# Start-up phase rebalanced: layer-norm work shared between the scalar and vector engines, early degree counts, and the order of the first chunk's matmuls

A Trainium2 kernel in raw Bass, reviewed for correctness before it was run.

## The reference

~~~python
import numpy as np
import jax
import jax.numpy as jnp
def _softmax(x, axis=-1):
    return jax.nn.softmax(x, axis=axis)
def _gelu(x):
    return jax.nn.gelu(x, approximate=True)
def _silu(x):
    return jax.nn.silu(x)
def _sigmoid(x):
    return jax.nn.sigmoid(x)
def _layernorm(x, axis=-1, eps=1e-05):
    m = jnp.mean(x, axis=axis, keepdims=True)
    v = jnp.var(x, axis=axis, keepdims=True)
    return (x - m) / jnp.sqrt(v + eps)
def _scatter_add(tgt, idx, src, axis=0):
    return tgt.at[idx].add(src)
def _segment_sum(src, seg, n):
    return jax.ops.segment_sum(src, seg, n)
kernel_name = 'mk_adj_preln_d1_adj_r2_907318'
def setup_inputs(seed: int=0):
    np.random.seed(seed)
    _w = jnp.asarray
    def _rec_inputs():
        import jax
        import jax.numpy as jnp
        _gk = jax.random.key(seed)
        x = -0.0002928 + 1 * jax.random.normal(jax.random.fold_in(_gk, 1), (8192, 256), jnp.float32)
        _w = (1.0 + jnp.arange(8192, dtype=jnp.float32)) ** (-0.5)
        _w = _w / _w.mean()
        _pij = jnp.clip(0.000244141 * _w[:, None] * _w[None, :], 0.0, 1.0)
        _a = jax.random.uniform(jax.random.fold_in(_gk, 2), (8192, 8192)) < _pij
        adj = _a.astype(jnp.int32)
        return (x, adj)
    x, adj = _rec_inputs()
    def _L0_gnn_setup():
        import jax, jax.numpy as jnp
        import numpy as np
        N, D_IN, D_OUT = (4096, 256, 256)
        key = jax.random.key(seed)
        ks = jax.random.split(key, 8)
        scale_in = 1.0 / np.sqrt(D_IN)
        scale_cat = 1.0 / np.sqrt(2 * D_OUT)
        return {'x': jax.random.normal(ks[0], (N, D_IN), dtype=jnp.float32), 'adj': jax.random.randint(ks[1], (N, N), 0, 2, dtype=jnp.int32), 'W_self': jax.random.uniform(ks[2], (D_IN, D_OUT), jnp.float32, -scale_in, scale_in), 'b_self': jax.random.uniform(ks[3], (D_OUT,), jnp.float32, -scale_in, scale_in), 'W_nb': jax.random.uniform(ks[4], (D_IN, D_OUT), jnp.float32, -scale_in, scale_in), 'b_nb': jax.random.uniform(ks[5], (D_OUT,), jnp.float32, -scale_in, scale_in), 'W_comb': jax.random.uniform(ks[6], (2 * D_OUT, D_OUT), jnp.float32, -scale_cat, scale_cat), 'b_comb': jax.random.uniform(ks[7], (D_OUT,), jnp.float32, -scale_cat, scale_cat)}
    _L0_gnn_all = _L0_gnn_setup()
    _L0_gnn_in = {k: v for k, v in _L0_gnn_all.items() if k in ('W_self', 'b_self', 'W_nb', 'b_nb', 'W_comb', 'b_comb')}
    del _L0_gnn_all
    return {'x': x, 'adj': adj, 'L0_gnn_W_self': _L0_gnn_in['W_self'], 'L0_gnn_b_self': _L0_gnn_in['b_self'], 'L0_gnn_W_nb': _L0_gnn_in['W_nb'], 'L0_gnn_b_nb': _L0_gnn_in['b_nb'], 'L0_gnn_W_comb': _L0_gnn_in['W_comb'], 'L0_gnn_b_comb': _L0_gnn_in['b_comb']}
def reference(x, adj, L0_gnn_W_self, L0_gnn_b_self, L0_gnn_W_nb, L0_gnn_b_nb, L0_gnn_W_comb, L0_gnn_b_comb):
    import jax
    import jax.numpy as jnp
    def _L0_gnn_ref(x, adj, W_self, b_self, W_nb, b_nb, W_comb, b_comb):
        import jax, jax.numpy as jnp
        import numpy as np
        N, D_IN, D_OUT = (4096, 256, 256)
        mask = (adj > 0).astype(x.dtype)
        deg = jnp.sum(mask, axis=1, keepdims=True)
        agg = mask @ x / jnp.maximum(deg, 1.0)
        self_f = x @ W_self + b_self
        nb_f = agg @ W_nb + b_nb
        combined = jnp.concatenate([self_f, nb_f], axis=-1)
        out = combined @ W_comb + b_comb
        return jax.nn.relu(out)
    h = jnp.maximum(_layernorm(x, axis=-1), 0.0)
    x = x + _L0_gnn_ref(h, adj, L0_gnn_W_self, L0_gnn_b_self, L0_gnn_W_nb, L0_gnn_b_nb, L0_gnn_W_comb, L0_gnn_b_comb)
    return x
_drawn_inputs = setup_inputs
def setup_inputs(seed=0):
    import zlib
    import numpy as np
    out = dict(_drawn_inputs(seed))
    spreads = {}
    factors = {'L0_gnn_b_self': 5.996, 'L0_gnn_b_nb': 5.291, 'L0_gnn_b_comb': 3.152}
    for name, (base, spread) in spreads.items():
        noise = np.random.default_rng([zlib.crc32(name.encode()), seed]).standard_normal(out[name].shape)
        drawn = base * np.exp(spread * noise) if base else spread * noise
        out[name] = jnp.asarray(drawn.astype(out[name].dtype))
    for name, factor in factors.items():
        out[name] = (out[name] * factor).astype(out[name].dtype)
    return out
~~~

## The kernel before

This version passed the check below.

~~~python
from contextlib import ExitStack
import concourse.bass as bass
from concourse import mybir
F32 = mybir.dt.float32
F16 = mybir.dt.float16
FP8 = mybir.dt.float8e4
I32 = mybir.dt.int32
U32 = mybir.dt.uint32
U8 = mybir.dt.uint8
ALU = mybir.AluOpType
ACT = mybir.ActivationFunctionType
P = 128
QUAD = 4
LANE = P // QUAD
SUB = 4
SCALE = 2.0 ** 11
ONE_BYTE = 64
EDGE = 2.0
EPS = 1e-5
STAGES = 4
MASKS = 8
XRING = 8
DONE = 16
GROUPS_OF_PAIR = [[0], [1], [2, 3], [4], [5], [6, 7], [], []]
FIRST_GROUPS = sum(map(len, GROUPS_OF_PAIR))
NORM_ON_VECTOR = (5, 11)
LOW_ON_VECTOR = (5, 9, 11, 13, 15)
COUNTS_BEFORE = {4: 0, 6: 1, 12: 2, 14: 3}
def up_to(e, some):
    return sum(i <= e for i in some)
def graph_layer(nc, x, adj, w_self, b_self, w_nb, b_nb, w_comb, b_comb, out):
    N, D = x.shape
    HALVES = D // P
    SPAN = N // QUAD
    WORDS = SPAN // SUB
    CHUNKS = SPAN // (LANE * SUB)
    ROWS = N // CHUNKS
    GROUPS = ROWS // LANE
    TILES = N // P
    PAIRS = (CHUNKS - 2) // 2
    assert D == 2 * P and ROWS == 512 and GROUPS == 16 and CHUNKS % 2 == 0
    assert GROUPS % STAGES == 0 and GROUPS % MASKS == 0 and CHUNKS % XRING == 0
    adj_v = adj.rearrange("(a c l s) (b f) -> a c l s b f", a=QUAD, c=CHUNKS, l=LANE, s=SUB, b=QUAD)
    x_v = x.rearrange("(a c l s) d -> a c l (s d)", a=QUAD, c=CHUNKS, l=LANE, s=SUB)
    out_v = out.rearrange("(a c l s) d -> a c l (s d)", a=QUAD, c=CHUNKS, l=LANE, s=SUB)
    with ExitStack() as ctx:
        def sb(name, shape, dt):
            return ctx.enter_context(nc.sbuf_tensor(name, shape, dt))
        def sem(name):
            return ctx.enter_context(nc.semaphore(name))
        mask_t = sb("mask_t", [P, 2, CHUNKS, GROUPS, LANE], U32)
        h16 = sb("h16", [P, 2, TILES, D], F16)
        stage = sb("stage", [P, STAGES, SPAN], I32)
        mask = sb("mask", [P, MASKS, SPAN], U8)
        counted = sb("counted", [P, 2, SPAN], U8)
        x_again = sb("x_again", [P, 2, SUB, D], F32)
        sum_t = sb("sum_t", [P, HALVES, ROWS], F32)
        h_t = sb("h_t", [P, HALVES, ROWS], F32)
        w1 = sb("w1", [P, HALVES, D], F32)
        w2 = sb("w2", [P, HALVES, D], F32)
        c_row = sb("c_row", [P, D], F32)
        ident16 = sb("ident16", [P, P], F16)
        fold = sb("fold", [P, QUAD, P], F16)
        layer = sb("layer", [P, 2, D], F32)
        deg_part = sb("deg_part", [P, 2, GROUPS], F32)
        deg16 = sb("deg16", [P, GROUPS], F16)
        deg = sb("deg", [P, SUB], F32)
        rdeg = sb("rdeg", [P, SUB], F32)
        spare = mask_t[:, 1, :, :, :].rearrange("p c g l -> p (c g l)").bitcast(F32)
        cursor = [0]
        def early(n):
            cursor[0] += n
            assert cursor[0] <= CHUNKS * ROWS
            return spare[:, cursor[0] - n:cursor[0]]
        x_ring = [early(SUB * D).rearrange("p (s d) -> p s d", s=SUB) for _ in range(XRING - 4)]
        x_ring += [x_again[:, n, :, :] for n in range(2)]
        x_ring += [t[:, :, :].rearrange("p h r -> p (h r)").rearrange("p (s d) -> p s d", s=SUB) for t in (sum_t, h_t)]
        ws = early(HALVES * D).rearrange("p (h n) -> p h n", h=HALVES)
        wn = early(HALVES * D).rearrange("p (h n) -> p h n", h=HALVES)
        wc = early(2 * HALVES * D).rearrange("p (h n) -> p h n", h=2 * HALVES)
        ws_t = early(HALVES * D).rearrange("p (m k) -> p m k", m=HALVES)
        wn_t = early(HALVES * D).rearrange("p (m k) -> p m k", m=HALVES)
        ident = early(P)
        ones = early(P)
        b_cols = early(2 * HALVES)
        b_wide = early(2 * HALVES * P).rearrange("p (h m) -> p h m", h=2 * HALVES)
        bc_row = layer[:, 0, :]
        few = sb("few", [P, 512], F32)
        taken = [0]
        def small(n):
            taken[0] += n
            return few[:, taken[0] - n:taken[0]]
        stats = small(2 * SUB * 6).rearrange("p (e s k) -> p e s k", e=2, s=SUB)
        mean_var = small(CHUNKS * SUB * 2).rearrange("p (e s k) -> p e s k", e=CHUNKS, s=SUB)
        var_s = small(2 * SUB).rearrange("p (e s) -> p e s", e=2)
        rstd = small(CHUNKS * SUB).rearrange("p (e s) -> p e s", e=CHUNKS)
        shift = small(CHUNKS * SUB).rearrange("p (e s) -> p e s", e=CHUNKS)
        power = small(2 * SUB).rearrange("p (e s) -> p e s", e=2)
        banks = [ctx.enter_context(nc.psum_tensor(f"bank{n}", [P, ROWS], F32)) for n in range(8)]
        sum_ps = [banks[0:2], banks[2:4]]
        h_ps = banks[4:6]
        out_ps = [b[:, :].rearrange("p (w n) -> p w n", w=2) for b in banks[6:8]]
        last_ps = out_ps + [b[:, :].rearrange("p (w n) -> p w n", w=2) for b in h_ps]
        self_c = mask_t[:, 0, 0:SUB * D // ROWS, :, :].rearrange("p c g l -> p (c g l)").bitcast(F32)
        stage_full = [sem(f"stage_full{n}") for n in range(STAGES)]
        masked = sem("masked")
        transposed = sem("transposed")
        counted_rows = sem("counted_rows")
        x_full = [sem(f"x_full{n}") for n in range(XRING)]
        stats_done = sem("stats_done")
        aggr_done = sem("aggr_done")
        var_ready = sem("var_ready")
        rstd_ready = sem("rstd_ready")
        normed = sem("normed")
        clipped = sem("clipped")
        high_ready = sem("high_ready")
        shift_ready = sem("shift_ready")
        low_pool = sem("low_pool")
        low_dve = sem("low_dve")
        w_loaded = sem("w_loaded")
        zeroed = sem("zeroed")
        ident_ready = sem("ident_ready")
        fold_ready = sem("fold_ready")
        wide_ready = sem("wide_ready")
        w_turned = sem("w_turned")
        wt_ready = sem("wt_ready")
        w_product = sem("w_product")
        w_ready = sem("w_ready")
        main_done = sem("main_done")
        sum_copied = sem("sum_copied")
        sum_copied_dve = sem("sum_copied_dve")
        self_last = sem("self_last")
        self_ready = sem("self_ready")
        h_turned = sem("h_turned")
        h_copied = sem("h_copied")
        deg16_ready = sem("deg16_ready")
        deg_summed = sem("deg_summed")
        deg_clamped = sem("deg_clamped")
        rdeg_ready = sem("rdeg_ready")
        projected = sem("projected")
        out_read = sem("out_read")
        added = sem("added")
        x_again_full = [sem(f"x_again_full{n}") for n in range(2)]
        out_ready = sem("out_ready")
        stored = sem("stored")
        block = ctx.enter_context(nc.Block())
        def mask_words(n_slot):
            return mask[:, n_slot, :].bitcast(U32)
        def wait_lows(eng, e):
            by_vector = up_to(e, LOW_ON_VECTOR)
            by_pool = e + 1 - by_vector
            eng.wait_ge(low_pool, by_pool)
            if by_vector:
                eng.wait_ge(low_dve, by_vector)
        @block.sync
        def _(sp):
            def load_group(s, g):
                sub, a = divmod(g, QUAD)
                for q in range(QUAD):
                    sp.dma_start(stage[LANE * q:LANE * (q + 1), g % STAGES, :],
                                 adj_v[a, s, :, sub, q, :]).then_inc(stage_full[g % STAGES], DONE)
            def load_x(dst, s, q, signal):
                sp.dma_start(dst[LANE * q:LANE * (q + 1), :], x_v[q, s, :, :]).then_inc(signal, DONE)
            for e in range(CHUNKS):
                if e >= XRING:
                    wait_lows(sp, e - XRING)
                for q in range(QUAD):
                    load_x(x_ring[e % XRING].rearrange("p s d -> p (s d)"), e, q, x_full[e % XRING])
                if e == 3:
                    for dst, w in ((wc, w_comb), (ws, w_self), (wn, w_nb)):
                        sp.dma_start(dst, w.rearrange("(h p) n -> p h n", p=P)).then_inc(w_loaded, DONE)
                    sp.dma_start(bc_row, b_comb.rearrange("(a n) -> a n", a=1).partition_broadcast(P)
                                 ).then_inc(w_loaded, DONE)
                    for n, b in enumerate((b_self, b_nb)):
                        sp.dma_start(b_cols[:, n * HALVES:(n + 1) * HALVES], b.rearrange("(h p) -> p h", p=P),
                                     allow_slow_non_contiguous=True).then_inc(w_loaded, DONE)
                for g in GROUPS_OF_PAIR[e // 2] if e % 2 else []:
                    if g >= STAGES:
                        sp.wait_ge(masked, g - STAGES + 1)
                    load_group(0, g)
            def load_chunk(s, g0, g1):
                for g in range(g0, g1):
                    sp.wait_ge(masked, s * GROUPS + (g - STAGES + 1))
                    load_group(s, g)
            def reload_x(s, parity, first=False):
                if not first:
                    sp.wait_ge(stored, (s - 1) * (QUAD * DONE))
                for q in range(QUAD):
                    load_x(x_again[:, parity, :, :].rearrange("p s d -> p (s d)"), s, q, x_again_full[parity])
            def store(s, parity, sub0=0, subs=SUB):
                sp.wait_ge(out_ready, s * SUB + (sub0 + subs))
                for q in range(QUAD):
                    sp.dma_start(out_v[q, s, :, sub0 * D:(sub0 + subs) * D],
                                 x_again[LANE * q:LANE * (q + 1), parity, sub0:sub0 + subs, :]
                                 .rearrange("p s d -> p (s d)")).then_inc(stored, DONE)
            load_chunk(0, FIRST_GROUPS, GROUPS)
            load_chunk(1, 0, 4)
            wait_lows(sp, CHUNKS - 1)
            reload_x(0, 0, first=True)
            load_chunk(1, 4, 8)
            reload_x(1, 1, first=True)
            load_chunk(1, 8, GROUPS)
            with sp.Fori(0, PAIRS) as k:
                for par in range(2):
                    s = k * 2 + (2 + par)
                    load_chunk(s, 0, GROUPS)
                    store(k * 2 + par, par)
                    reload_x(k * 2 + (2 + par), par)
            store(CHUNKS - 2, 0)
            store(CHUNKS - 1, 1, 0, SUB // 2)
            store(CHUNKS - 1, 1, SUB // 2, SUB // 2)
            sp.wait_ge(stored, (CHUNKS + 1) * QUAD * DONE)
        @block.gpsimd
        def _(pool):
            pool.memset(ident, 0.0).then_inc(zeroed, 1)
            pool.memset(ones, 1.0).then_inc(zeroed, 1)
            pool.memset(power, -0.5).then_inc(zeroed, 1)
            pool.memset(fold[:, :, :], 0.0).then_inc(zeroed, 1)
            pool.wait_ge(zeroed, 4)
            pool.affine_select(out=ident, in_=ident, compare_op=ALU.not_equal, fill=1.0, base=0,
                               pattern=[[-1, P]], channel_multiplier=1).then_inc(ident_ready, 1)
            def rstd_of(pair):
                two = slice(2 * pair, 2 * pair + 2)
                pool.wait_ge(aggr_done, 2 * SUB * (pair + 1))
                pool.tensor_scalar(var_s, mean_var[:, two, :, 1], EPS, SCALE ** -2,
                                   ALU.add, ALU.mult).then_inc(var_ready, 1)
                pool.wait_ge(var_ready, pair + 1)
                pool.tensor_tensor(rstd[:, two, :], var_s, power, ALU.pow).then_inc(rstd_ready, 1)
            def remainder(e):
                pool.wait_ge(high_ready, e + 1)
                tiles = slice(SUB * e, SUB * (e + 1))
                pool.tensor_tensor(h16[:, 1, tiles, :], x_ring[e % XRING], h16[:, 0, tiles, :],
                                   ALU.subtract).then_inc(low_pool, 1)
            for pair in range(CHUNKS // 2 + 2):
                if 2 * pair < CHUNKS:
                    rstd_of(pair)
                for e in (2 * pair - 4, 2 * pair - 3):
                    if e >= 0 and e not in LOW_ON_VECTOR:
                        remainder(e)
        @block.scalar
        def _(act):
            def count(s, g, parity):
                act.wait_ge(masked, s * GROUPS + (g + 1))
                if not (isinstance(s, int) and s == 0 and g < 2):
                    act.wait_ge(counted_rows, s * GROUPS + (g - 1))
                act.activation(counted[:, g % 2, :], mask[:, g % MASKS, :], ACT.Copy,
                               accum_out=deg_part[:, parity, g:g + 1]).then_inc(counted_rows, 1)
            for e in range(CHUNKS):
                t = x_ring[e % XRING]
                if e in COUNTS_BEFORE:
                    count(0, COUNTS_BEFORE[e], 0)
                if e in NORM_ON_VECTOR:
                    act.wait_ge(normed, up_to(e, NORM_ON_VECTOR) * SUB)
                else:
                    act.wait_ge(shift_ready, e // 2 + 1)
                    for sub in range(SUB):
                        act.activation(t[:, sub, :], t[:, sub, :], ACT.Relu, bias=shift[:, e, sub:sub + 1],
                                       scale=rstd[:, e, sub:sub + 1]).then_inc(clipped, 1)
                    act.wait_ge(clipped, (e + 1 - up_to(e, NORM_ON_VECTOR)) * SUB)
                act.activation(h16[:, 0, SUB * e:SUB * (e + 1), :], t, ACT.Relu).then_inc(high_ready, 1)
                if e == 0:
                    act.wait_ge(w_loaded, 6 * DONE)
                    act.wait_ge(zeroed, 4)
                    for j in range(2 * HALVES):
                        act.activation(b_wide[:, j, :], ones, ACT.Copy, scale=b_cols[:, j:j + 1]).then_inc(wide_ready, 1)
                if e == 1:
                    act.wait_ge(w_turned, 1)
                    act.activation(ws_t.rearrange("p m k -> p (m k)"), banks[4][:, :], ACT.Copy).then_inc(wt_ready, 1)
                    act.activation(wn_t.rearrange("p m k -> p (m k)"), banks[5][:, :], ACT.Copy).then_inc(wt_ready, 1)
            act.wait_ge(w_product, 1)
            act.activation(w1[:, :, :].rearrange("p h n -> p (h n)"), banks[6][:, :], ACT.Copy).then_inc(w_ready, 1)
            act.activation(w2[:, :, :].rearrange("p h n -> p (h n)"), banks[7][:, :], ACT.Copy).then_inc(w_ready, 1)
            for g in range(len(COUNTS_BEFORE), GROUPS):
                count(0, g, 0)
            def chunk_counts(s, parity, g0=0, g1=GROUPS, wait=False):
                if wait:
                    act.wait_ge(deg16_ready, s - 1)
                for g in range(g0, g1):
                    count(s, g, parity)
            def drain_h(s):
                act.wait_ge(h_turned, s + 1)
                for half in range(HALVES):
                    act.activation(h_t[:, half, :], h_ps[half][:, :], ACT.Copy).then_inc(h_copied, 1)
            def drain_sum(s, parity, halves=range(HALVES)):
                act.wait_ge(main_done, s + 1)
                for half in halves:
                    act.activation(sum_t[:, half, :], sum_ps[parity][half][:, :], ACT.Copy).then_inc(sum_copied, 1)
            def drain(s, parity, first=False):
                if first:
                    wait_lows(act, CHUNKS - 1)
                else:
                    act.wait_ge(projected, s * SUB)
                drain_sum(s, parity)
                drain_h(s)
            chunk_counts(1, 1, 0, 4)
            drain(0, 0, first=True)
            chunk_counts(1, 1, 4)
            chunk_counts(2, 0, 0, 9, wait=True)
            drain(1, 1)
            chunk_counts(2, 0, 9)
            chunk_counts(3, 1, wait=True)
            with act.Fori(1, PAIRS) as k:
                for par in range(2):
                    drain(k * 2 + par, par)
                    chunk_counts(k * 2 + (2 + par), par, wait=True)
            drain(CHUNKS - 2, 0)
            act.wait_ge(projected, (CHUNKS - 1) * SUB)
            drain_h(CHUNKS - 1)
            drain_sum(CHUNKS - 1, 1, [0])
        @block.tensor
        def _(pe):
            pe.wait_ge(w_loaded, 6 * DONE)
            pe.wait_ge(ident_ready, 2)
            for w, bank in ((ws, banks[4]), (wn, banks[5])):
                for m in range(HALVES):
                    for kk in range(HALVES):
                        at = m * D + kk * P
                        mm = pe.transpose(bank[:, at:at + P], w[:, kk, m * P:(m + 1) * P], ident)
            mm.then_inc(w_turned, 1)
            pe.wait_ge(wt_ready, 2)
            for n, (w_t, bank) in enumerate(((ws_t, banks[6]), (wn_t, banks[7]))):
                for kk in range(HALVES):
                    for m in range(HALVES):
                        pe.matmul(bank[:, kk * D:(kk + 1) * D], w_t[:, m, kk * P:(kk + 1) * P],
                                  wc[:, n * HALVES + m, :], start=(m == 0), stop=(m == HALVES - 1))
            pe.wait_ge(wide_ready, 2 * HALVES)
            for m in range(2 * HALVES):
                mm = pe.matmul(banks[3][:, 0:D], b_wide[:, m, :], wc[:, m, :],
                               start=(m == 0), stop=(m == 2 * HALVES - 1))
            mm.then_inc(w_product, 1)
            def sum_step(parity, e, sub, rows=slice(0, ROWS)):
                words = mask_t[:, parity, e, :, :].rearrange("p g l -> p (g l)").bitcast(FP8)
                rhs = words.rearrange("p (i s) -> p i s", s=SUB)[:, rows, sub]
                for half in range(HALVES):
                    for part in range(2):
                        mm = pe.matmul(sum_ps[parity][half][:, rows],
                                       h16[:, part, SUB * e + sub, half * P:(half + 1) * P], rhs,
                                       start=(rows.start == 0 and e == 0 and sub == 0 and part == 0),
                                       stop=(rows.stop == ROWS and e == CHUNKS - 1 and sub == SUB - 1 and part == 1))
                return mm
            def turn_h(s, first=False):
                if not first:
                    pe.wait_ge(h_copied, s * HALVES)
                for half in range(HALVES):
                    for sub in range(SUB):
                        for part in range(2):
                            lhs = h16[:, part, bass.ds(s * SUB + sub, 1), half * P:(half + 1) * P]
                            mm = pe.matmul(h_ps[half][:, sub * P:(sub + 1) * P],
                                           lhs.rearrange("p o d -> p (o d)"), ident16[:, :],
                                           start=(part == 0), stop=(part == 1))
                mm.then_inc(h_turned, 1)
            def sum_degrees(s, bank, first=False):
                if first:
                    pe.wait_ge(fold_ready, QUAD * QUAD)
                pe.wait_ge(deg16_ready, s + 1)
                for a in range(QUAD):
                    mm = pe.matmul(bank[:, 0:SUB], fold[:, a, :], deg16[:, a:GROUPS:QUAD],
                                   start=(a == 0), stop=(a == QUAD - 1))
                mm.then_inc(deg_summed, 1)
            def project(s, sub, first=False):
                if sub == 0:
                    pe.wait_ge(h_copied, s * HALVES + HALVES)
                if not (first and sub < 2):
                    pe.wait_ge(out_read, s * SUB + (sub - 1))
                rows = slice(sub * P, (sub + 1) * P)
                for n, (src, w) in enumerate(((h_t, w1), (sum_t, w2))):
                    for half in range(HALVES):
                        mm = pe.matmul(out_ps[sub % 2][:, n, :], src[:, half, rows], w[:, half, :],
                                       start=(half == 0), stop=(half == HALVES - 1))
                mm.then_inc(projected, 1)
            def chunk(s, parity, before, parts=1, projections=(11, 19, 27, 35), first=False):
                if first:
                    pe.wait_ge(w_ready, 3)
                else:
                    pe.wait_ge(rdeg_ready, s - 1)
                if parts == 1:
                    pe.wait_ge(transposed, s * GROUPS + GROUPS)
                turn_h(before, first)
                for part in range(parts):
                    if parts > 1:
                        pe.wait_ge(transposed, s * GROUPS + (part + 1) * (GROUPS // parts))
                    rows = slice(part * (ROWS // parts), (part + 1) * (ROWS // parts))
                    for tile in range(TILES):
                        mm = sum_step(parity, tile // SUB, tile % SUB, rows)
                        at, rest = divmod(part * TILES + tile, parts)
                        if rest:
                            continue
                        if at == 7:
                            pe.wait_ge(sum_copied, before * HALVES + HALVES)
                            sum_degrees(before, sum_ps[1 - parity][0], first)
                        if at in projections:
                            project(before, projections.index(at), first)
                        if s is last:
                            ahead_of_last(at)
                mm.then_inc(main_done, 1)
            last = CHUNKS - 1
            def project_last(sub, n, src, w):
                for half in range(HALVES):
                    mm = pe.matmul(last_ps[sub][:, n, :], src[:, half, sub * P:(sub + 1) * P], w[:, half, :],
                                   start=(half == 0), stop=(half == HALVES - 1))
                return mm
            def ahead_of_last(at):
                if at == 40:
                    turn_h(last)
                if at == 48:
                    sum_degrees(last, sum_ps[(last - 1) % 2][0])
                if at == 52:
                    pe.wait_ge(h_copied, (last + 1) * HALVES)
                    pe.wait_ge(out_read, last * SUB)
                    for sub in range(SUB):
                        mm = project_last(sub, 0, h_t, w1)
                    mm.then_inc(self_last, 1)
            QUARTER = GROUPS // 4
            def quarter(n, e):
                for sub in range(SUB):
                    mm = sum_step(0, e, sub, slice(n * P, (n + 1) * P))
                return mm
            pe.wait_ge(transposed, QUARTER)
            for e in range(CHUNKS):
                wait_lows(pe, e)
                quarter(0, e)
                if e == CHUNKS - 4:
                    pe.wait_ge(transposed, 2 * QUARTER)
                if e >= CHUNKS - 4:
                    for n in range(4):
                        quarter(1, (e - (CHUNKS - 4)) * 4 + n)
            for n in range(2, 4):
                pe.wait_ge(transposed, (n + 1) * QUARTER)
                for e in range(CHUNKS):
                    mm = quarter(n, e)
            mm.then_inc(main_done, 1)
            chunk(1, 1, 0, parts=4, first=True)
            chunk(2, 0, 1, parts=2, projections=(9, 11, 13, 15))
            with pe.Fori(1, PAIRS) as k:
                for par in (1, 0):
                    chunk(k * 2 + (2 - par), par, k * 2 + (1 - par))
            chunk(last, last % 2, last - 1)
            pe.wait_ge(sum_copied, (last + 1) * HALVES - 1)
            pe.wait_ge(sum_copied_dve, 1)
            for sub in range(SUB):
                project_last(sub, 1, sum_t, w2).then_inc(projected, 1)
        @block.vector
        def _(dve):
            def form_mask(s, g):
                dve.wait_ge(stage_full[g % STAGES],
                            (s * (GROUPS // STAGES) + (g // STAGES + 1)) * (QUAD * DONE))
                if not (isinstance(s, int) and s == 0 and g < MASKS):
                    dve.wait_ge(counted_rows, s * GROUPS + (g - MASKS + 1))
                    dve.wait_ge(transposed, s * GROUPS + (g - MASKS + 1))
                dve.tensor_scalar(mask[:, g % MASKS, :], stage[:, g % STAGES, :], 0.0, float(ONE_BYTE),
                                  ALU.is_gt, ALU.mult).then_inc(masked, 1)
            def turn_mask(s, g, parity):
                dve.wait_ge(masked, s * GROUPS + (g + 1))
                src = mask_words(g % MASKS).rearrange("p (c l) -> p c l", l=LANE)
                dve.transpose(mask_t[:, parity, :, g, :], src).then_inc(transposed, 1)
            def stats_of(e):
                dve.wait_ge(x_full[e % XRING], (e // XRING + 1) * QUAD * DONE)
                for sub in range(SUB):
                    dve.bn_stats(stats[:, e % 2, sub, :], x_ring[e % XRING][:, sub, :]).then_inc(stats_done, 1)
                dve.wait_ge(stats_done, (e + 1) * SUB)
                for sub in range(SUB):
                    dve.bn_aggr(mean_var[:, e, sub, :], stats[:, e % 2, sub, :]).then_inc(aggr_done, 1)
            def normalise(pair):
                dve.wait_ge(rstd_ready, pair + 1)
                dve.scalar_tensor_tensor(shift[:, 2 * pair:2 * pair + 2, :], mean_var[:, 2 * pair:2 * pair + 2, :, 0], -1.0,
                                         rstd[:, 2 * pair:2 * pair + 2, :], ALU.mult, ALU.mult).then_inc(shift_ready, 1)
                for e in (2 * pair, 2 * pair + 1):
                    for sub in range(SUB if e in NORM_ON_VECTOR else 0):
                        t = x_ring[e % XRING][:, sub, :]
                        dve.tensor_scalar(t, t, mean_var[:, e, sub, 0:1], rstd[:, e, sub:sub + 1],
                                          ALU.subtract, ALU.mult).then_inc(normed, 1)
            def remainder(e):
                dve.wait_ge(high_ready, e + 1)
                tiles = slice(SUB * e, SUB * (e + 1))
                flat = "p s d -> p (s d)"
                dve.scalar_tensor_tensor(h16[:, 1, tiles, :].rearrange(flat), x_ring[e % XRING].rearrange(flat), 0.0,
                                         h16[:, 0, tiles, :].rearrange(flat), ALU.max, ALU.subtract
                                         ).then_inc(low_dve, 1)
            def pack(s, parity, first=False):
                dve.wait_ge(counted_rows, s * GROUPS + GROUPS)
                if not first:
                    dve.wait_ge(deg_summed, s)
                dve.tensor_scalar(deg16[:, :], deg_part[:, parity, :], 1.0 / ONE_BYTE, None, ALU.mult).then_inc(deg16_ready, 1)
            def invert_degrees(s, bank):
                dve.wait_ge(deg_summed, s + 1)
                dve.tensor_scalar(deg[:, :], bank[:, 0:SUB], 1.0, EDGE * SCALE, ALU.max, ALU.mult
                                  ).then_inc(deg_clamped, 1)
                dve.wait_ge(deg_clamped, s + 1)
                dve.reciprocal(rdeg[:, :], deg[:, :]).then_inc(rdeg_ready, 1)
            def finish(pair, parity, sub):
                s = pair * 2 + parity
                dve.wait_ge(projected, s * SUB + (sub + 1))
                if sub == 0:
                    dve.wait_ge(rdeg_ready, s + 1)
                    dve.wait_ge(x_again_full[parity], (pair + 1) * (QUAD * DONE))
                y = layer[:, sub % 2, :]
                xa = x_again[:, parity, sub, :]
                dve.scalar_tensor_tensor(y, out_ps[sub % 2][:, 1, :], rdeg[:, sub:sub + 1], c_row[:, :],
                                         ALU.mult, ALU.add).then_inc(added, 1)
                dve.wait_ge(added, s * SUB + (sub + 1))
                dve.scalar_tensor_tensor(y, out_ps[sub % 2][:, 0, :], 1.0 / SCALE, y,
                                         ALU.mult, ALU.add).then_inc(out_read, 1)
                dve.wait_ge(out_read, s * SUB + (sub + 1))
                dve.scalar_tensor_tensor(xa, y, 0.0, xa, ALU.max, ALU.add).then_inc(out_ready, 1)
            dve.wait_ge(ident_ready, 1)
            dve.tensor_copy(ident16[:, :], ident).then_inc(ident_ready, 1)
            for q in range(QUAD):
                rows = slice(LANE * q, LANE * (q + 1))
                for a in range(QUAD):
                    dve.tensor_copy(fold[rows, a, LANE * a:LANE * (a + 1)], ident[rows, rows]
                                    ).then_inc(fold_ready, 1)
            for pair in range(CHUNKS // 2 + 2):
                groups = GROUPS_OF_PAIR[pair] if 2 * pair < CHUNKS else []
                if 2 * pair < CHUNKS:
                    stats_of(2 * pair)
                if 1 <= pair <= CHUNKS // 2:
                    normalise(pair - 1)
                if 2 * pair < CHUNKS:
                    stats_of(2 * pair + 1)
                for g in groups:
                    form_mask(0, g)
                for g in groups:
                    turn_mask(0, g, 0)
                for e in (2 * pair - 4, 2 * pair - 3):
                    if e >= 0 and e in LOW_ON_VECTOR:
                        remainder(e)
            for g in range(FIRST_GROUPS, GROUPS):
                form_mask(0, g)
                turn_mask(0, g, 0)
            dve.wait_ge(w_product, 1)
            dve.tensor_tensor(c_row[:, :], banks[3][:, 0:D], bc_row, ALU.add).then_inc(w_ready, 1)
            for g in range(GROUPS):
                form_mask(1, g)
                if g == 0:
                    wait_lows(dve, CHUNKS - 1)
                    dve.wait_ge(w_ready, 3)
                else:
                    turn_mask(1, g - 1, 1)
                if g == 5:
                    pack(0, 0, first=True)
                if g == 6:
                    invert_degrees(0, sum_ps[0][0])
                if g in (8, 10, 12, 14):
                    finish(0, 0, (g - 8) // 2)
            turn_mask(1, GROUPS - 1, 1)
            for g in range(GROUPS):
                form_mask(2, g)
                if g == 0:
                    dve.wait_ge(main_done, 1)
                else:
                    turn_mask(2, g - 1, 0)
                if g == 7:
                    pack(1, 1)
                if g == 11:
                    invert_degrees(1, sum_ps[1][0])
                if g >= 12:
                    finish(0, 1, g - 12)
            turn_mask(2, GROUPS - 1, 0)
            for g in range(GROUPS):
                form_mask(3, g)
                if g == 0:
                    dve.wait_ge(main_done, 2)
                else:
                    turn_mask(3, g - 1, 1)
                if g == 3:
                    pack(2, 0)
            turn_mask(3, GROUPS - 1, 1)
            with dve.Fori(2, PAIRS + 1) as k:
                for par in range(2):
                    s = k * 2 + par
                    for g in range(GROUPS):
                        form_mask(s, g)
                        if g == 0:
                            dve.wait_ge(main_done, s - 1)
                        else:
                            turn_mask(s, g - 1, par)
                        if g == 3:
                            invert_degrees(s - 2, sum_ps[par][0])
                            pack(s - 1, 1 - par)
                        if g in (5, 7, 9, 11):
                            finish(k - 1, par, (g - 5) // 2)
                    turn_mask(s, GROUPS - 1, par)
            last = CHUNKS - 1
            invert_degrees(last - 1, sum_ps[0][0])
            pack(last, 1)
            for sub in range(SUB):
                finish(last // 2, 0, sub)
            invert_degrees(last, sum_ps[0][0])
            dve.wait_ge(self_last, 1)
            dve.wait_ge(main_done, last)
            for sub in range(SUB):
                dve.scalar_tensor_tensor(self_c[:, sub * D:(sub + 1) * D], last_ps[sub][:, 0, :], 1.0 / SCALE,
                                         c_row[:, :], ALU.mult, ALU.add).then_inc(self_ready, 1)
            dve.wait_ge(rdeg_ready, last + 1)
            dve.wait_ge(x_again_full[1], (last // 2 + 1) * (QUAD * DONE))
            dve.wait_ge(self_ready, SUB)
            dve.wait_ge(main_done, last + 1)
            dve.tensor_copy(sum_t[:, 1, :], sum_ps[1][1][:, :]).then_inc(sum_copied_dve, 1)
            for sub in range(SUB):
                dve.wait_ge(projected, last * SUB + (sub + 1))
                y = layer[:, sub % 2, :]
                xa = x_again[:, 1, sub, :]
                dve.scalar_tensor_tensor(y, last_ps[sub][:, 1, :], rdeg[:, sub:sub + 1],
                                         self_c[:, sub * D:(sub + 1) * D], ALU.mult, ALU.add).then_inc(added, 1)
                dve.wait_ge(added, last * SUB + (sub + 1))
                dve.scalar_tensor_tensor(xa, y, 0.0, xa, ALU.max, ALU.add).then_inc(out_ready, 1)
_INS = ["x", "adj", "L0_gnn_W_self", "L0_gnn_b_self", "L0_gnn_W_nb", "L0_gnn_b_nb", "L0_gnn_W_comb", "L0_gnn_b_comb"]
def kernel(**inputs):
    import numpy as np
    import concourse.bacc as bacc
    from concourse.bass_utils import run_bass_kernel_spmd
    nc = bacc.Bacc("TRN2", target_bir_lowering=False, num_devices=1)
    arrays, args = {}, []
    for name in _INS:
        a = np.ascontiguousarray(inputs[name])
        arrays[f"in_{name}_dram"] = a
        args.append(nc.dram_tensor(f"in_{name}_dram", a.shape, mybir.dt.from_np(a.dtype), kind="ExternalInput").ap())
    shape = arrays["in_x_dram"].shape
    out = nc.dram_tensor("out_0_dram", shape, F32, kind="ExternalOutput").ap()
    graph_layer(nc, *args, out)
    r = run_bass_kernel_spmd(nc, [arrays], core_ids=[0])
    return r.results[0]["out_0_dram"]
~~~

## The change

The change shortens the phase before the first chunk's sums are complete. It moves the normalisation of chunks 14 and 15 from the scalar engine to the vector engine and takes one early degree count out of the scalar engine's normalisation loop. On the tensor engine, the second quarter of the first chunk now starts at chunk 9 and is spread over chunks 9 to 15, where it used to be bunched into the last four. This keeps the matmuls dense while the last activations arrive.

~~~diff
--- before.py
+++ after.py
@@ -22,11 +22,11 @@
 XRING = 8
 DONE = 16
 GROUPS_OF_PAIR = [[0], [1], [2, 3], [4], [5], [6, 7], [], []]
 FIRST_GROUPS = sum(map(len, GROUPS_OF_PAIR))
-NORM_ON_VECTOR = (5, 11)
+NORM_ON_VECTOR = (5, 11, 14, 15)
 LOW_ON_VECTOR = (5, 9, 11, 13, 15)
-COUNTS_BEFORE = {4: 0, 6: 1, 12: 2, 14: 3}
+COUNTS_BEFORE = {4: 0, 6: 1, 12: 2}
 def up_to(e, some):
     return sum(i <= e for i in some)
 def graph_layer(nc, x, adj, w_self, b_self, w_nb, b_nb, w_comb, b_comb, out):
     N, D = x.shape
@@ -410,21 +410,23 @@
                     for sub in range(SUB):
                         mm = project_last(sub, 0, h_t, w1)
                     mm.then_inc(self_last, 1)
             QUARTER = GROUPS // 4
+            SECOND_QUARTER = (9, lambda e: 0 if e < 9 else min(e + 1, 4 * e - 34))
             def quarter(n, e):
                 for sub in range(SUB):
                     mm = sum_step(0, e, sub, slice(n * P, (n + 1) * P))
                 return mm
             pe.wait_ge(transposed, QUARTER)
+            behind = 0
             for e in range(CHUNKS):
                 wait_lows(pe, e)
                 quarter(0, e)
-                if e == CHUNKS - 4:
+                if e == SECOND_QUARTER[0]:
                     pe.wait_ge(transposed, 2 * QUARTER)
-                if e >= CHUNKS - 4:
-                    for n in range(4):
-                        quarter(1, (e - (CHUNKS - 4)) * 4 + n)
+                while behind < SECOND_QUARTER[1](e):
+                    quarter(1, behind)
+                    behind += 1
             for n in range(2, 4):
                 pe.wait_ge(transposed, (n + 1) * QUARTER)
                 for e in range(CHUNKS):
                     mm = quarter(n, e)
~~~

## The check

The check is the build for the chip, then a run in the instruction-level simulator with its race detector on. The run must end, and the outputs must be finite and agree with the reference within bounds. The ways it can end:

A. it passes
B. a data race: two accesses to the same memory (SBUF, PSUM or DRAM) that nothing orders, a PSUM bank conflict among them
C. a semaphore race: a wait that different increments can meet, or an increment or clear that is not ordered with a wait and can change what the wait sees
D. deadlock or hang: instructions wait on each other for ever, whether the build finds the cycle, the simulator stops, or the run times out
E. NaN or inf turns up in an output or on the way
F. wrong values: finite, but they differ from the reference by more than the check allows
G. a read of memory that was never written or still holds another tile's data, or an access out of bounds
H. the build refuses the kernel: no space, an operand or instruction that the hardware rules do not allow, or a check of the builder such as low-precision accumulation
I. the chip stops the program with an error

## The review, before the run

**PE schedule.** The bound `min(e + 1, 4 * e - 34)` gives 2, 6, 10, 13, 14, 15, 16 for e = 9..15.
- `behind` therefore ends at 16, and all sixteen `quarter(1, …)` calls run exactly once.
- The bound never exceeds e + 1, so `quarter(1, behind)` only touches chunks covered by `wait_lows(pe, e)`.
- Rows 128..255 need mask groups 4..7. `pe.wait_ge(transposed, 2 * QUARTER)` at e == 9 precedes the first such call.

**Deadlock through that wait.** `transposed` reaches 8 when the vector engine turns groups 6 and 7 at pair 5. That needs x chunks 10 and 11 (lows 2 and 3) and adjacency groups 6 and 7 (`masked` 3 and 4). None of these depends on PE work that comes after that wait. Closed.

**PSUM.** In each `sum_ps[0]` bank, only the first matmul of `quarter(0, 0)` has `start`. It clears the written-bits of the whole bank, as the Trainium skill's page on PSUM describes. Quarter 1 uses disjoint columns and begins later, so its first write overwrites and later ones add. The new interleaving is safe.

**Counts.** `COUNTS_BEFORE` has three entries, so the tail loop starts at g = 3 and each group is counted once. `form_mask(0, 11)` needs `counted_rows` 4. The scalar engine supplies it after its loop and `w_product`, neither of which waits for that mask. Closed.

**Semaphores of the moved normalisation.**
- `normed` rises by 4 for each of chunks 5, 11, 14 and 15, in that order. The scalar engine waits for 12 at e = 14 and 16 at e = 15.
- `clipped` at e = 13 needs (14 − 2)·4 = 48, and twelve chunks are clipped by then.
- `normalise(7)` runs at vector pair 8, before `remainder(13)` and `remainder(15)`, so no cycle forms.

**Ordering on the x ring.** Chunks 14 and 15 sit in `sum_t` and `h_t`.
- The vector engine writes them in place after `rstd_ready`, which follows `aggr_done` and hence the `bn_stats` reads.
- The scalar engine reads after `normed`; the remainders read after `high_ready`.
- The first drain waits for all lows before it writes those buffers. No race is visible.

**Values of the moved normalisation.** This place deserves the least trust. The two normalisation paths leave different data in the ring slot.
- The scalar path writes `ACT.Relu` back into `t`, so the slot holds the clipped value.
- The vector path applies only `ALU.subtract, ALU.mult`, so the slot keeps negative values. Only the copy into `h16[:, 0]` is clipped.

The remainder must match the path. The vector `remainder` uses `ALU.max, ALU.subtract`, which clips again. The Pool one is a plain `ALU.subtract` of `x_ring[e % XRING]` and `h16[:, 0, tiles, :]`.

`LOW_ON_VECTOR` is still `(5, 9, 11, 13, 15)`. Before the change, both vector-normalised chunks, 5 and 11, were in it. Now 15 is in it and 14 is not, so the Pool engine computes chunk 14's remainder.

For a normalised value z < 0, the high part is 0 and the low part becomes z − 0 = z, scaled by 2048. High plus low is then z instead of 0. The ReLU is lost for all of chunk 14: 128 rows in each of four spans, 512 nodes.

**Size of the error.** About half of those entries are wrong, with a typical size near 0.8.
- Through `w1` (entries about 0.015) the error vector of norm about 11 gives roughly 0.17 per output before the final ReLU. The correct self term has a similar size.
- All 512 rows are hit through the self term. Rows with a neighbour in chunk 14 are hit through the aggregate as well; about 4 to 5 percent of edges point there.
- Over the whole output this is around 3 percent in relative norm, with single elements off by several tenths. The high/low fp16 split aims at far smaller errors.
- The values stay finite: 2048·z is far below the fp16 limit.

**Build.** No new operand forms, tiles or dtypes appear.

Chances: A 5%, B 2%, C 1%, D 2%, E 0.5%, F 88%, G 0.5%, H 0.5%, I 0.5%.

Forecast: F

## The result

The version gave wrong values.

~~~text
output 0 (8192, 256): relative error 3.244e-02 (under 2e-2 is asked for); farthest at (3901, 142): 1.6707513332366943 for 0.7549628019332886
~~~

## The repair

A later version passed the same check. Against the failing version:

~~~diff
--- before.py
+++ after.py
@@ -24,7 +24,7 @@
 GROUPS_OF_PAIR = [[0], [1], [2, 3], [4], [5], [6, 7], [], []]
 FIRST_GROUPS = sum(map(len, GROUPS_OF_PAIR))
 NORM_ON_VECTOR = (5, 11, 14, 15)
-LOW_ON_VECTOR = (5, 9, 11, 13, 15)
+LOW_ON_VECTOR = (5, 9, 11, 14, 15)
 COUNTS_BEFORE = {4: 0, 6: 1, 12: 2}
 def up_to(e, some):
     return sum(i <= e for i in some)
@@ -232,9 +232,9 @@
                 pool.tensor_tensor(h16[:, 1, tiles, :], x_ring[e % XRING], h16[:, 0, tiles, :],
                                    ALU.subtract).then_inc(low_pool, 1)
             for pair in range(CHUNKS // 2 + 2):
-                if 2 * pair < CHUNKS:
-                    rstd_of(pair)
                 for e in (2 * pair - 4, 2 * pair - 3):
+                    if e % 2 and 2 * pair < CHUNKS:
+                        rstd_of(pair)
                     if e >= 0 and e not in LOW_ON_VECTOR:
                         remainder(e)
         @block.scalar
~~~

## Which parts matter

Each of these was run through the same check:

- only the part of the repair at lines 27 to 27 (from `LOW_ON_VECTOR = (5, 9, 11, 13, 15)`) of the failing version: passed the check
- only the part of the repair at lines 235 to 238 (from `if 2 * pair < CHUNKS:`) of the failing version: gave wrong values, as before

## Why

**Two normalisation paths.** The chunks' ring slots hold different data according to which engine normalised them.
- On the scalar path the activation writes `ACT.Relu` of the scaled and shifted `t` back into `t`. The slot then holds the clipped value.
- On the vector path, `normalise` writes `dve.tensor_scalar(t, t, mean_var[:, e, sub, 0:1], rstd[:, e, sub:sub + 1], ALU.subtract, ALU.mult)`. The slot keeps its negative values. Only the copy into `h16[:, 0, …]` is clipped.

**Two remainder paths.** The vector remainder applies `ALU.max, ALU.subtract` with 0.0, so it clips again and is right after either normalisation. The Pool remainder is a plain `ALU.subtract` of the slot and the high part. It is right only after the scalar path.

So every chunk in `NORM_ON_VECTOR` must also be in `LOW_ON_VECTOR`. The old sets were `(5, 11)` and `(5, 9, 11, 13, 15)`, which keep that rule. The change made the first set `(5, 11, 14, 15)` and left the second alone. Chunk 15 was already in the second set; chunk 14 was not.

**The arithmetic.** Pool computes the low part of chunk 14. Take an entry whose scaled normalised value z is negative. The high part is 0 and the low part is z − 0 = z, held in fp16. The matmuls that read `h16` add both parts, so they use z where the reference uses 0. The ReLU after the layer norm is lost for the whole chunk.

**The message.**
- With `QUAD = 4` and 8192 rows, a span is 2048 rows and a chunk takes 128 rows of each span.
- Row 3901 lies 1853 rows into the second span, and 1853 // 128 = 14. The farthest element is in chunk 14.
- The chunk holds 512 of the 8192 rows. About half of a row's 256 entries are negative, so the error vector of h has norm about 11. Entries of `w1` are near 0.015, which gives about 0.17 per output before the last ReLU.
- Over one sixteenth of the rows, against outputs of size about 1, that is 3 to 4 percent. The tool reports 3.244e-02 against 2e-2.
- Rows with neighbours in chunk 14 are also disturbed, through the aggregate.

**The repair.** The line `LOW_ON_VECTOR = (5, 9, 11, 14, 15)` is the cure; alone it passed. Chunk 14's remainder now runs with `ALU.max`. Chunk 13 moves to Pool, which is right because the scalar engine clips it. The counts still follow, because `wait_lows` and the Pool loop read the same tuple. This restores the lost ReLU and does not merely satisfy the bound.

The move of `rstd_of(pair)` between the two remainders of a pair has nothing to do with the fault. `2 * pair - 3` is always odd, so it still runs once per pair, only later in Pool's order. Alone it gave wrong values as before.

The new tensor-engine order for the second quarter and the dropped entry in `COUNTS_BEFORE` remain in the passing version, so they are not at fault.

**Not settled.** No run kept 13 in the set beside 14. By the code that should pass too, since the vector remainder is right for both kinds of slot (not run). No run separates the self-term error from the aggregate error.

## On a chip

A chip should give the same kind of wrong values, with no error raised: the instructions are legal and ordered, and the subtraction simply has an unclipped operand. This rests on the kernel's code; no chip run is shown.

## The review in hindsight

The forecast was right and the cause was named exactly. The deciding step was to compare what each normalisation path leaves in the ring slot, and then to ask which remainder reads it: "Now 15 is in it and 14 is not, so the Pool engine computes chunk 14's remainder." That came from laying the changed tuple beside an unchanged one.

The size estimate also held. It gave "around 3 percent in relative norm"; the run showed 3.244e-02, and row 3901 falls in chunk 14. The estimate of single errors, "several tenths", was a little low for the worst element, which is off by about 0.92.

The clearance of the tensor-engine schedule, the `normed` and `clipped` counts and the early degree counts agrees with the repaired version, which keeps all of them and passes.

## What to carry to other kernels

When work is moved to another engine by editing an index list, compare what the two paths leave in the shared buffer, not only the value handed on directly. Here one path left a clipped slot and the other an unclipped one, and only one of the two readers clipped again. Look for other lists that must contain the edited one, and check every member against them. Here the semaphore counts derived from the lists followed the edit, so no hang or race pointed at the mismatch.
